# A change to a kernel

A Trainium2 kernel in raw Bass. Each change is traced through the code before it is run; then its result is given, and at the end why.

## The inputs

The reference program's inputs, by name, type and shape:

~~~text
L0_attn_x: float32 [4, 1024, 256]
L0_attn_W_in: float32 [256, 1024]
L0_attn_W_conv: float32 [512, 1, 3]
L0_attn_W_xproj: float32 [512, 96]
L0_attn_W_dt: float32 [64, 512]
L0_attn_b_dt: float32 [512]
L0_attn_W_out: float32 [512, 256]
L0_attn_ln_g: float32 [512]
L0_attn_ln_b: float32 [512]
L0_ffn_input_ids: int32 [2, 128]
L0_ffn_gate_w: float32 [16, 256]
L0_ffn_gate_b: float32 [16]
L0_ffn_w13: float32 [16, 256, 256]
L0_ffn_w2: float32 [16, 256, 128]
L0_ffn_w13_s: float32 [256, 256]
L0_ffn_w2_s: float32 [256, 128]
L1_attn_Wq: float32 [256, 256]
L1_attn_bq: float32 [256]
L1_attn_Wk: float32 [256, 256]
L1_attn_bk: float32 [256]
L1_attn_Wv: float32 [256, 256]
L1_attn_bv: float32 [256]
L1_attn_Wo: float32 [256, 256]
L1_attn_bo: float32 [256]
L1_ffn_Wr: float32 [256, 16]
L1_ffn_br: float32 [16]
L1_ffn_W1: float32 [16, 256, 256]
L1_ffn_b1: float32 [16, 256]
L1_ffn_g1: float32 [16, 256]
L1_ffn_be1: float32 [16, 256]
L1_ffn_W2: float32 [16, 256, 256]
L1_ffn_b2: float32 [16, 256]
~~~

## The kernel

This version passes the check below. Parts that the changes do not touch are left out, as marked.

~~~python
from contextlib import ExitStack
import concourse.bass as bass
import numpy as np
from concourse import mybir
ALU = mybir.AluOpType
ACT = mybir.ActivationFunctionType
AX = mybir.AxisListType
F32 = mybir.dt.float32
F16 = mybir.dt.float16
BF16 = mybir.dt.bfloat16
I32 = mybir.dt.int32
P = 128
D = 256
KD = D // P
B, L = 4, 1024
N = B * L
NT = N // P
TB = L // P
DI, DS, DTR = 512, 16, 64
SM = DTR
CI = DI // P
G = L // 512
EPS = 1e-5
# ... lines 24 to 42 left out
def hold(eng, T):
    eng.sem_inc(T["held"], 1)
def mixer(nc, T, W):
    with ExitStack() as ctx:
        def sb(name, shape, dt=F32):
            return ctx.enter_context(nc.sbuf_tensor("mx_" + name, shape, dt))
        def sem(name):
            return ctx.enter_context(nc.semaphore("mx_" + name))
        ident = T["ident"]
        x1 = T["x1"]
        xin = x1[:, :, :].rearrange("p t d -> p (t d)").rearrange("p (k n) -> p k n", k=KD)
        w_in = sb("w_in", [P, KD, 2 * DI])
# ... lines 55 to 99 left out
        mv = sb("mv", [P, TB, 2])
# ... lines 101 to 141 left out
            def ps(name):
                return pctx.enter_context(nc.psum_tensor("mx_" + name, [P, 512], F32))
# ... lines 144 to 359 left out
            def _(pool):
                pool.wait_ge(y_var_done, 1)
                pool.tensor_tensor(y_rs[:, :], y_var[:, :], T["half"][:, 0:NT], ALU.pow).then_inc(y_rs_done, 1)
        mixer_out(nc, T, ctx, sem, x_res, x1, ident, zs, zsil, yz, yn, yrep, w_out, ln_g, ln_b,
                  res, xo, xoT, stats, mv, x_var, x_rs)
def steps(eng, n, depth, unroll, body):
    first = -(-depth // unroll)
    loops = n // unroll - first
    for s in range(first * unroll):
        body(s, s // unroll, s % unroll, lambda k: 0 <= s - k < n)
    with eng.Fori(first, first + loops) as h:
        for q in range(unroll):
            body(h * unroll + q, h, q, lambda k: True)
    for s in range((first + loops) * unroll, n + depth):
        body(s, s // unroll, s % unroll, lambda k: 0 <= s - k < n)
def mixer_out(nc, T, ctx, sem, x_res, x1, ident, zs, zsil, yz, yn, yrep, w_out, ln_g, ln_b, res, xo, xoT,
# ... lines 376 to 394 left out
    with ExitStack() as pctx, nc.Block() as block:
        pY = [pctx.enter_context(nc.psum_tensor(f"mx_pY{i}", [P, 512], F32)) for i in range(2)]
        pO = [pctx.enter_context(nc.psum_tensor(f"mx_pO{i}", [P, 512], F32)) for i in range(2)]
        pX = [pctx.enter_context(nc.psum_tensor(f"mx_pX{i}", [P, 512], F32)) for i in range(2)]
        pG = pctx.enter_context(nc.psum_tensor("mx_pG", [P, 512], F32))
# ... lines 400 to 551 left out
        def _(sp):
            for i in range(2):
                sp.sem_inc(x1_stored[i], 16)
            def body(s, h, q, on):
                sp.wait_ge(xo_done, (s + 3) * GT)
                sp.dma_start(T["x1_d"].rearrange("(t p) d -> p t d", p=P)[:, bass.ds(s * GT, GT), :],
                             xo[:, q * GT:(q + 1) * GT, :]).then_inc(x1_stored[q], 16)
            steps(sp, NG, 0, 2, body)
            for i in range(2):
                sp.wait_ge(x1_stored[i], 16 * (NG // 2 + 1))
IN0 = 128
# ... lines 563 to 580 left out
class Sems:
    def __init__(self, nc, ctx, prefix):
        self.make = lambda name: ctx.enter_context(nc.semaphore(prefix + name))
        self.made = {}
    def __call__(self, name):
        if name not in self.made:
            self.made[name] = self.make(name)
        return self.made[name]
def experts0(nc, T, n, pre):
    with ExitStack() as ctx:
        S = Sems(nc, ctx, pre)
        sb = lambda name, shape, dt=F32: ctx.enter_context(nc.sbuf_tensor(pre + name, shape, dt))
        xT = [sb(f"xT{i}", [P, KD, P]) for i in range(2)]
        sg = [sb(f"sg{i}", [P, IN0]) for i in range(2)]
        hh = [sb(f"hh{i}", [P, IN0]) for i in range(2)]
        hT = [sb(f"hT{i}", [P, P]) for i in range(2)]
# ... lines 597 to 599 left out
        ident, w13, w2 = T["ident"], T["w13"], T["w2"]
        xT_full, xT_done = S("xT_full"), S("xT_done")
        h_full, sg_done, hh_done = S("h_full"), S("sg_done"), S("hh_done")
        ht_full, ht_done = S("ht_full"), S("ht_done")
        y_full, y_done = S("y_full"), S("y_done")
# ... lines 605 to 607 left out
        with ExitStack() as pctx, nc.Block() as block:
            pX, pH, pHT, pY = ([pctx.enter_context(nc.psum_tensor(f"{pre}{nm}{i}", [P, 512], F32))
                                for i in range(2)] for nm in ("pX", "pH", "pHT", "pY"))
            @block.gpsimd
            def _(pool):
                def body(s, h, q, on):
                    if q % 4 == 0:
                        pool.wait_ge(xT_full, s + 4)
                        hold(pool, T)
                        pool.tensor_copy(ix[q // 4][:, :], T["slot_tok"][:, bass.ds(s, 4)]).then_inc(ix_done, 1)
                        pool.wait_ge(ix_done, h * 2 + q // 4 + 1)
                        hold(pool, T)
                    pool.indirect_dma_start(xg[q][:, :], None, T["x1_d"],
                                            bass.IndirectOffsetOnAxis(ap=ix[q // 4][:, q % 4:q % 4 + 1], axis=0)).then_inc(x_in[q], 16)
                steps(pool, n, 0, 8, body)
            @block.sync
            def _(sp):
                def body(s, h, q, on):
                    sp.wait_ge(y_done, s + 3)
                    sp.dma_start(T["y_d"][bass.ds(s * P, P), :], yo[q % 2][:, :]).then_inc(y_stored[q % 2], 16)
                steps(sp, n, 0, 4, body)
                for i in range(2):
                    sp.wait_ge(y_stored[i], 16 * (n // 2 + 1))
# ... lines 631 to 712 left out
def dispatch(nc, T, K, n_tiles, sigmoid, tok_id, pre):
    with ExitStack() as ctx:
        sb = lambda name, shape, dt=F32: ctx.enter_context(nc.sbuf_tensor(pre + name, shape, dt))
# ... lines 716 to 739 left out
        before = sb("before", [P, n_tiles, E_])
# ... lines 741 to 755 left out
        with ExitStack() as pctx, nc.Block() as block:
            pW, pN, pI = (pctx.enter_context(nc.psum_tensor(pre + nm, [P, 512], F32)) for nm in ("pW", "pN", "pI"))
            @block.scalar
            def _(act):
                act.sem_inc(hw_done, 4)
                if sigmoid:
                    act.activation(score[:, :, :], T["logits"][:, :, :], ACT.Sigmoid).then_inc(exp_done, 1)
                else:
                    act.wait_ge(cent_done, 1)
                    act.activation(work[:, :, :], cand[:, :, :], ACT.Exp).then_inc(exp_done, 1)
                def body(t, h, q, on):
                    act.wait_ge(hi_done, t + 1)
                    act.wait_ge(hot_used, t + 1)
                    hold(act, T)
                    act.activation(oh_hw[q][:, :, :], oh_hi[q][:, :, :], ACT.Identity,
                                   scale=tok_id[:, bass.ds(t, 1)]).then_inc(hw_done, 1)
                steps(act, NT, 0, 4, body)
            @block.vector
            def _(dve):
# ... lines 775 to 798 left out
                for k in range(1, K):
                    src = oh[0] if k <= 1 else cand
# ... lines 801 to 851 left out
                def body(t, h, q, on):
                    dve.wait_ge(hot_used, t + 1)
                    dve.tensor_tensor(oh_lo[q][:, :, :], io4[:, 0:P, 0:K],
                                      lo[:, bass.ds(t, 1), :].broadcast_to([P, P, K]), ALU.is_equal).then_inc(lo_done, 1)
                    dve.wait_ge(hw_done, t + 1)
                    dve.tensor_tensor(oh_hi[q][:, :, :], io4[:, 0:n_tiles, 0:K],
                                      hi[:, bass.ds(t, 1), :].broadcast_to([P, n_tiles, K]), ALU.is_equal).then_inc(hi_done, 1)
# ... lines 859 to 862 left out
            def _(pe):
# ... lines 864 to 868 left out
                def add(t, q, first=False, last=False):
                    pe.wait_ge(lo_done, t + 1)
                    pe.wait_ge(hw_done, t + 5)
                    for k in range(K):
                        mm = pe.matmul(pI[:, 0:n_tiles], oh_lo[q][:, :, k], oh_hw[q][:, :, k],
                                       start=first and k == 0, stop=last and k == K - 1)
# ... lines 875 to 880 left out
                for q in range(4):
                    add(NT - 4 + q, q, last=q == 3)
# ... lines 883 to 893 stand in the diff
        var = [sb(f"var{i}", [P, 4]) for i in range(2)]
        rs = [sb(f"rs{i}", [P, 4]) for i in range(2)]
        xo = [sb(f"xo{i}", [P, D]) for i in range(4)]
        ident = T["ident"]
        own_sem, ix_done, summed = S("own"), S("ix_done"), S("summed")
        y_in = [S(f"y_in{i}") for i in range(4)]
        var_done, rs_done = S("var"), S("rs")
        xo_done, xo_turned, xT_done = S("xo"), S("turned"), S("xT")
        stored = [S(f"stored{i}") for i in range(4)]
        if first:
            xc, sg, hh, hT = ([sb(f"{nm}{i}", [P, w]) for i in range(2)]
                              for nm, w in (("xc", D), ("sg", IN0), ("hh", IN0), ("hT", P)))
            xcT = [sb(f"xcT{i}", [P, KD, P]) for i in range(2)]
            xc_done, xc_turned, xcT_done = S("xc"), S("xc_turned"), S("xcT")
            h_full, sg_done, hh_done = S("h_full"), S("sg"), S("hh")
            hh_turned, hT_done, y_full, y_added = S("hh_turned"), S("hT"), S("y_full"), S("y_added")
# ... lines 910 to 918 stand in the diff
                        if q % 4 == 0:
                            pool.wait_ge(summed, s)
                            hold(pool, T)
                            pool.tensor_copy(ix[q // 4][:, :, :], T["slot_of"][:, bass.ds(s, 4), 0:K]).then_inc(ix_done, 1)
                            pool.wait_ge(ix_done, g + 1)
                        pool.wait_ge(summed, s + 1)
                        hold(pool, T)
                        for k in range(K):
                            pool.indirect_dma_start(yg[q % 4][:, k, :], None, T["y_d"],
                                                    bass.IndirectOffsetOnAxis(ap=ix[q // 4][:, q % 4, k:k + 1], axis=0)
                                                    ).then_inc(y_in[q % 4], 16)
                    if q % 4 == 2 and on(4):
# ... lines 931 to 937 stand in the diff
                dve.sem_inc(xo_done, 8)
# ... lines 939 to 951 stand in the diff
                        g = (q - A) // 4
                        dve.wait_ge(xo_done, t + 1)
# ... lines 954 to 960 stand in the diff
                        for k in range(K):
                            ins = dve.scalar_tensor_tensor(
                                out=sm[r][:, :], in0=yg[r % 4][:, k, :],
                                scalar=T["slot_w"][:, bass.ds(t, 1), k:k + 1].rearrange("p a k -> p (a k)"),
                                in1=src, op0=ALU.mult, op1=ALU.add)
                            src = sm[r][:, :]
                            if k < K - 1:
# ... lines 968 to 971 left out
                        own.step(dve.bn_stats(st[r % 2][:, :], sm[r][:, :]))
# ... lines 973 to 980 stand in the diff
                        dve.wait_ge(stored[r % 4], (h * 2 + g + 1) * 16)
                        if first:
# ... lines 983 to 989 stand in the diff
                    sp.sem_inc(stored[i], 16)
                if first:
                    n = KD * 3 * D
# ... lines 993 to 1001 stand in the diff
                for i in range(4):
                    sp.wait_ge(stored[i], 16 * (NT // 4 + 1))
            if first:
# ... lines 1005 to 1011 stand in the diff
                        if on(0):
                            pe.wait_ge(xc_done, s + 1)
                            pe.wait_ge(xcT_done, s + 1)
                            for k in range(KD):
                                mm = pe.transpose(pC[:, k * P:(k + 1) * P], xc[q % 2][:, k * P:(k + 1) * P], ident[:, :])
                            mm.then_inc(xc_turned, 1)
# ... lines 1018 to 1037 stand in the diff
                            pe.wait_ge(xT_done, t + 1)
# ... lines 1039 to 1045 stand in the diff
                        act.sem_inc(s, n)
                    act.wait_ge(T["x1_in"], 16)
                    def body(s, h, q, on):
                        if on(0):
                            act.wait_ge(xc_turned, s + 1)
                            hold(act, T)
                            act.activation(xc[q % 2][:, :], acc[:, bass.ds(s, 1), :].rearrange("p a d -> p (a d)"),
                                           ACT.Identity).then_inc(xc_done, 1)
                            act.wait_ge(xc_turned, s + 3)
                            act.wait_ge(h_full, s + 1)
                            act.activation(xcT[q % 2][:, :, :].rearrange("p k n -> p (k n)"), pC[:, 0:D],
                                           ACT.Identity).then_inc(xcT_done, 1)
                        if on(1):
# ... lines 1059 to 1075 stand in the diff
H, DH = 16, 16
BL = 32
# ... lines 1078 to 1087 left out
    out, first = [], 0
# ... lines 1089 to 1097 left out
    out, first = [], 0
# ... lines 1099 to 1115 left out
        for r, rho, nh, ns, first in GROUPS:
# ... lines 1117 to 1128 left out
        for r, ns, first in FGROUPS:
# ... lines 1130 to 1138 left out
def rope_tables():
    freq = (1.0 / np.float32(15000.0) ** (np.arange(0, D, 2, dtype=np.float32) / np.float32(D))).astype(np.float32)
# ... lines 1141 to 1244 stand in the diff
        sem = lambda name: ctx.enter_context(nc.semaphore("at_" + name))
        NS = BL // SEG
        HR = B * H
        qk, v = T["qk"], T["v"]
        n0 = NS * N0 * H
        cnt0, cntc, sc = T["w_qkv"][:, 0:n0], T["w_qkv"][:, n0:n0 + NC], T["w_qkv"][:, n0 + NC:n0 + 2 * NC]
# ... lines 1251 to 1279 left out
        with nc.Block() as block:
            @block.sync
            def _(sp):
                for dst, src in ((cnt0[:, :], W["cnt0"]), (cntc[:, :], W["cntc"]), (cntf[:, :], W["cntf"])):
                    sp.dma_start(dst, src).then_inc(tabs, 16)
# ... lines 1285 to 1288 left out
                src = T["far_d"].rearrange("(b n) a h c d -> b h n a (c d)", b=B)
                for b in range(B):
                    sp.dma_start(fq[b * H:(b + 1) * H, :, :, :].rearrange("h (n a) c d -> h n a (c d)", a=2),
                                 src[b]).then_inc(far_in, 16)
# ... lines 1293 to 1302 left out
                sp.dma_start(T["x2b"], T["x2_d"].rearrange("(p i) d -> p i d", i=BL)).then_inc(T["x2_in"], 16)
                sp.wait_ge(fb_in, 16 * B * 2)
            @block.scalar
            def _(act):
                act.wait_ge(e_req, 1)
                act.activation(fs[:, :], fs[:, :], ACT.Exp).then_inc(e_done, 1)
                act.wait_ge(e_req, 2)
                act.activation(fg[:, :, :], fg[:, :, :], ACT.Exp).then_inc(e_done, 1)
                act.activation(s0[:, :, :, :], s0[:, :, :, :], ACT.Exp).then_inc(e_done, 1)
                act.wait_ge(e_req, 3)
                act.activation(sc[:, :], sc[:, :], ACT.Exp).then_inc(e_done, 1)
# ... lines 1314 to 1372 left out
            def _(dve):
# ... lines 1374 to 1473 left out
                def halves(buf, r, rho, nh, ns, first):
                    return buf[:, first // 2:(first + ns * 4 * nh) // 2].rearrange("p (s a h) -> p s a h", s=ns, a=2)
# ... lines 1476 to 1573 left out
def attend_out(nc, T, W):
    with ExitStack() as ctx:
        S = Sems(nc, ctx, "ao_")
        sb = lambda name, shape, dt=F32: ctx.enter_context(nc.sbuf_tensor("ao_" + name, shape, dt))
        w = sb("w", [P, KD, D])
        bias = sb("bias", [P, D])
# ... lines 1580 to 1586 left out
        mv = [sb(f"mv{i}", [P, 2]) for i in range(2)]
        var = [sb(f"var{i}", [P, 1]) for i in range(2)]
        rs = [sb(f"rs{i}", [P, 1]) for i in range(2)]
        o, x2b, x3, ident = T["o"], T["x2b"], T["x1"], T["ident"]
        x2_in, w_in = T["x2_in"], S("w_in")
        oc_done, oT_full, oT_done, y_full, res_done, own_sem = (S("oc"), S("oT_full"), S("oT"), S("y_full"), S("res"), S("own"))
        var_done, rs_done, xo_done, xT_full, xT_done, g_full, lg_done = (S("var"), S("rs"), S("xo"), S("xT_full"),
                                                                       S("xT"), S("g_full"), S("lg"))
        xb_done, x3_done, stored = S("xb"), S("x3"), [S(f"stored{i}") for i in range(2)]
        with ExitStack() as pctx, nc.Block() as block:
            pT, pO, pX, pG = ([pctx.enter_context(nc.psum_tensor(f"ao_{nm}{i}", [P, 512], F32)) for i in range(2)]
# ... lines 1598 to 1605 left out
                def body(s, h, q, on):
                    for dst, src in (((T["w1"], W["W1"]), (T["w2b"], W["W2"]))[q],):
                        sp.dma_start(dst[:, bass.ds(h, 1), :, :], src.rearrange("e (k p) n -> p e k n", p=P)[:, bass.ds(h, 1), :, :]
                                     ).then_inc(T["w1_in"], 16)
                    sp.wait_ge(xo_done, s + 3)
                    sp.dma_start(T["x3_d"].rearrange("(p i) d -> p i d", i=BL)[:, bass.ds(s, 1), :]
                                 .rearrange("p i d -> p (i d)"), xo[q][:, :]).then_inc(stored[q], 16)
# ... lines 1613 to 1619 left out
                def body(s, h, q, on):
                    if on(3):
                        t, r = s - 3, (q - 3) % 2
                        pool.wait_ge(var_done, t + 1)
                        pool.tensor_tensor(rs[r][:, :], var[r][:, :], T["half"][:, 0:1], ALU.pow).then_inc(rs_done, 1)
                    if on(0):
                        pool.wait_ge(res_done, s + 1)
                        hold(pool, T)
                        pool.tensor_tensor(xb[q][:, :], x2b[:, bass.ds(s, 1), :].rearrange("p a d -> p (a d)"),
                                           bias[:, :], ALU.add).then_inc(xb_done, 1)
# ... lines 1630 to 1728 left out
def experts1(nc, T, n, pre):
    with ExitStack() as ctx:
        S = Sems(nc, ctx, pre)
        sb = lambda name, shape, dt=F32: ctx.enter_context(nc.sbuf_tensor(pre + name, shape, dt))
# ... lines 1733 to 1737 left out
        hT = [sb(f"hT{i}", [P, KD, P]) for i in range(2)]
        yo = [sb(f"yo{i}", [P, D]) for i in range(2)]
        st = [sb(f"st{i}", [P, 6]) for i in range(2)]
        mv = [sb(f"mv{i}", [P, 2]) for i in range(2)]
        var = [sb(f"var{i}", [P, 1]) for i in range(2)]
        rs = [sb(f"rs{i}", [P, 1]) for i in range(2)]
        ident, w1, w2, b1, b2, g1, be1 = (T[k] for k in ("ident", "w1", "w2b", "b1", "b2", "g1", "be1"))
        ix_done, xT_full, xT_done, h_full, hb_done = S("ix_done"), S("xT_full"), S("xT_done"), S("h_full"), S("hb_done")
        own_sem, var_done, rs_done, hn_done = S("own"), S("var_done"), S("rs_done"), S("hn_done")
        hT_full, hT_done, y_full, y_done = S("hT_full"), S("hT_done"), S("y_full"), S("y_done")
# ... lines 1748 to 1750 left out
        with ExitStack() as pctx, nc.Block() as block:
            pX, pH, pHT, pY = ([pctx.enter_context(nc.psum_tensor(f"{pre}{nm}{i}", [P, 512], F32))
# ... lines 1753 to 1771 left out
            def _(sp):
                for i in range(2):
                    sp.sem_inc(y_stored[i], 16)
                def body(s, h, q, on):
                    sp.wait_ge(y_done, s + 3)
                    sp.dma_start(T["y_d"][bass.ds(s * P, P), :], yo[q % 2][:, :]).then_inc(y_stored[q % 2], 16)
                steps(sp, n, 0, 4, body)
                for i in range(2):
                    sp.wait_ge(y_stored[i], 16 * (n // 2 + 1))
# ... lines 1781 to 1849 left out
            def _(dve):
# ... lines 1851 to 1855 left out
                def body(s, h, q, on):
                    experts.before(h, q)
                    if on(1):
# ... lines 1859 to 1863 left out
                        dve.tensor_tensor(hb[r][:, :], pH[r][:, 0:D], row(b1, e), ALU.add).then_inc(hb_done, 1)
# ... lines 1865 to 1868 left out
                        dve.tensor_scalar(var[r][:, :], mv[r][:, 1:2], EPS, None, ALU.add).then_inc(var_done, 1)
                        own.close()
                    experts.after(h, q)
                    if on(2):
# ... lines 1873 to 1875 left out
                        dve.tensor_scalar(hn[r][:, :], hb[r][:, :], mv[r][:, 0:1], rs[r][:, 0:1],
                                          ALU.subtract, ALU.mult).then_inc(hn_done, 1)
                    if on(4):
                        t, r = s - 4, q % 2
                        e = experts.of(q, 4)
                        dve.wait_ge(y_full, t + 3)
                        dve.wait_ge(y_stored[r], (h * 4 + (q - 4) // 2 + 1) * 16)
                        dve.tensor_tensor(yo[r][:, :], pY[r][:, 0:D], row(b2, e), ALU.add).then_inc(y_done, 1)
# ... lines 1884 to 1899 left out
def network(nc, W):
    with ExitStack() as ctx:
        def sb(name, shape, dt=F32):
            return ctx.enter_context(nc.sbuf_tensor(name, shape, dt))
        def sem(name):
            return ctx.enter_context(nc.semaphore(name))
# ... lines 1906 to 1908 left out
        R = sb("R", [P, CI * N])
        ident = sb("ident_sb", [P, P])
# ... lines 1911 to 1913 left out
        T = {
            "x1": x, "v": x, "ident": ident, "half": half, "zs": R[:, :].rearrange("p (c n) -> p c n", c=CI),
            "held": sem("held"), "w_ins": sem("ws_in"), "w0_in": sem("w0_in"), "w1_in": sem("w1_in"),
            "rope_in": sem("rope_in"), "x2_in": sem("x2_in"), "w_ns": 32, "w0_n": 32, "w1_n": 16 * (2 * E_ + 4),
            "mixed": dram("mixed", [2, N]), "states": dram("states", [N]),
            "x1_d": dram("x1_d", [N, D]), "x2_d": dram("x2_d", [N, D]), "x3_d": dram("x3_d", [N, D]),
            "y_d": dram("y_d", [SLOTS0 * P, D]),
            "far_d": dram("far_d", [P, 2, H, 3, DH]), "fo_d": dram("fo_d", [B * H, NJ, DH + 2]),
            "w13s": sb("w13s", [P, KD, 2 * IN0]), "w2s": sb("w2s", [P, D]),
# ... lines 1923 to 1929 stand in the diff
            "slot_of": sb("slot_of", [P, NT, 4], I32), "slot_w": sb("slot_w", [P, NT, 4]),
            "c32": {"rev": c32[:, 0:16], "thr": c32[:, 16:48], "iota": c32[:, 48:192]},
# ... lines 1932 to 1936 left out
        T["w_qkv_in"], T["logits_io"], T["x1_in"] = sem("w_qkv_in"), sem("logits_io"), sem("x1_in")
# ... lines 1938 to 1943 left out
            def _(pool):
                pool.memset(half[:, :], -0.5).then_inc(half_done, 1)
                pool.wait_ge(half_done, 1)
        def early_loads(sp):
            for dst, src, s in (
# ... lines 1949 to 1956 left out
                sp.dma_start(dst, src).then_inc(s, 16)
# ... lines 1958 to 1961 left out
            def _(pool):
                pool.sem_clear(stage_sems)
            @block.sync
            def _(sp):
                sp.dma_start(T["logits_d"].rearrange("(t p) e -> p t e", p=P), T["logits"][:, :, :]).then_inc(T["logits_io"], 16)
                sp.wait_ge(T["logits_io"], 16)
                sp.dma_start(T["logits"][:, :, :], T["logits_d"].rearrange("(p i) e -> p i e", i=BL)).then_inc(T["logits_io"], 16)
                sp.wait_ge(T["logits_io"], 32)
                sp.dma_start(x[:, :, :], T["x1_d"].rearrange("(p i) d -> p i d", i=BL)).then_inc(T["x1_in"], 16)
                sp.dma_start(T["w13"], W["w13T"].rearrange("e (k p) n -> p e k n", p=P)).then_inc(T["w0_in"], 16)
                sp.dma_start(T["w2"], W["w2T"].rearrange("e p n -> p e n")).then_inc(T["w0_in"], 16)
        dispatch(nc, T, 4, SLOTS0, True, c32[:, 224:256], "d0_")
        experts0(nc, T, SLOTS0, "e0_")
# ... lines 1975 to 1982 stand in the diff
            T.update({
                "qk": qk, "o": qk[:, :, 0:D], "x2b": qk[:, :, D:2 * D],
                "o_diag": lambda a: bass.AP(flat.tensor, a * H * 2 * D, [flat.ap[0], [2 * D + DH, H], [1, DH]]),
                "prodc": R[:, 0:n_c], "prodf": R[:, n_c:n_c + n_f],
                "far": R[:, n_c + n_f:n_c + n_f + n_far].rearrange("p (a h c d) -> p a h c d", a=2, h=H, c=3),
                "fq": R[0:B * H, n_c + n_f + n_far:n_c + n_f + n_far + NJ * 3 * DH]
# ... lines 1989 to 1995 stand in the diff
            attend_out(nc, T, W)
        T["b1"], T["b2"] = sb("b1", [P, E_, D]), sb("b2", [P, E_, D])
        T["g1"], T["be1"] = sb("g1", [P, KD, E_]), sb("be1", [P, KD, E_])
        T["route_b"] = route_b[1]
        with nc.Block() as block:
            @block.gpsimd
            def _(pool):
                pool.sem_clear(stage_sems)
            @block.sync
            def _(sp):
                for dst, src in ((T["b1"], W["b1"]), (T["b2"], W["b2"])):
                    sp.dma_start(dst[:, :, :].rearrange("p e n -> p (e n)"),
                                 src.rearrange("e n -> (e n)").partition_broadcast(P)).then_inc(T["w1_in"], 16)
                for dst, src in ((T["g1"], W["g1T"]), (T["be1"], W["be1T"])):
                    sp.dma_start(dst[:, :, :], src.rearrange("(k p) e -> p k e", p=P)).then_inc(T["w1_in"], 16)
# ... lines 2011 to 2036 left out
    W = {name: nc.dram_tensor("in_" + name, a.shape, mybir.dt.from_np(a.dtype), kind="ExternalInput").ap()
         for name, a in arrays.items()}
# ... lines 2039 to 2042 left out
~~~

## The check

Each version is built for the chip and then run in the instruction-level simulator with its race detector on. The run must end, and the outputs must be finite and agree with the reference within bounds. A version can fail by a data race, a semaphore race, a deadlock, NaN or inf, wrong values, a read of memory that it has not written, or a refusal by the build. The simulator fills memory that was never written with NaN and refuses most reads of bytes that still belong to an earlier tile.

## Change 1, to the kernel above

~~~diff
--- before.py
+++ after.py
@@ -883,11 +883,26 @@
 def combine(nc, T, K, acc, out_rows, first, pre):
     LAG = 7
     A = 3 if first else 0
+    X = A + LAG + 1
     with ExitStack() as ctx:
         sb = lambda name, shape, dt=F32: ctx.enter_context(nc.sbuf_tensor(pre + name, shape, dt))
         S = Sems(nc, ctx, pre)
         ix = [sb(f"ix{i}", [P, 4, K], I32) for i in range(2)]
-        yg = [sb(f"yg{i}", [P, K, D]) for i in range(4)]
+        if first:
+            area = T["area"]
+            yg = [area[:, i * K * D:(i + 1) * K * D].rearrange("p (k d) -> p k d", k=K) for i in range(4)]
+            raw, tc_, ts_ = ([area[:, (4 * K + 4 * j + 2 * i) * D:(4 * K + 4 * j + 2 * i + 2) * D] for i in range(2)]
+                             for j in range(3))
+            lhs = [area[:, (4 * K + 12 + i) * D:(4 * K + 13 + i) * D].rearrange("p (k n) -> p k n", k=KD) for i in range(2)]
+            w = T["w_qkv"][:, 0:KD * 3 * D].rearrange("p (k n) -> p k n", k=KD)
+            bias = T["w_qkv"][:, KD * 3 * D:(KD + 1) * 3 * D]
+            qk, v, cs = T["qk"], T["v"], T["rope"]
+            qk_full, v_full, raw_done, v_done = S("qk_full"), S("v_full"), S("raw_done"), S("v_done")
+            ts_done, rot0, rot_done = S("ts_done"), S("rot0"), S("rot_done")
+            ts0, rot1 = S("ts0"), S("rot1")
+            halves = lambda ap: ap.rearrange("p (a h n) -> p a h n", a=2, h=2)
+        else:
+            yg = [sb(f"yg{i}", [P, K, D]) for i in range(4)]
         sm = [sb(f"sm{i}", [P, D]) for i in range(8)]
         st = [sb(f"st{i}", [P, 6]) for i in range(2)]
         mv = sb("mv", [P, 8, 2])
@@ -910,9 +925,12 @@
         with ExitStack() as pctx, nc.Block() as block:
             ps = lambda nm, n: [pctx.enter_context(nc.psum_tensor(f"{pre}{nm}{i}", [P, 512], F32)) for i in range(n)]
             if first:
-                (pX,), (pC,), pH, pHT, pY = ps("pX", 1), ps("pC", 1), ps("pH", 2), ps("pHT", 2), ps("pY", 2)
+                (pX,), (pC,), pQ = ps("pX", 1), ps("pC", 1), ps("pQ", 2)
+                (pH,), (pHT,), (pY,), (pV,) = (ps(nm, 1) for nm in ("pH", "pHT", "pY", "pV"))
             @block.gpsimd
             def _(pool):
+                if first:
+                    pool.sem_inc(ts_done, 2)
                 def body(s, h, q, on):
                     g = h * 2 + q // 4
                     if on(0):
@@ -931,7 +949,19 @@
                         pool.wait_ge(var_done, g)
                         r = (q // 4 - 1) % 2
                         pool.tensor_tensor(rs[r][:, :], var[r][:, :], T["half"][:, 0:4], ALU.pow).then_inc(rs_done, 1)
-                steps(pool, NT, LAG, 8, body)
+                    if first and on(X + 3):
+                        t, r = s - X - 3, (q - X - 3) % 2
+                        pool.wait_ge(T["rope_in"], T["rope_n"])
+                        pool.wait_ge(raw_done, t + 3)
+                        pool.wait_ge(rot_done, t + 1)
+                        hold(pool, T)
+                        x, o = halves(raw[r]), halves(ts_[r])
+                        sin = cs[:, bass.ds(t, 1), 1, :].broadcast_to([P, 2, D // 2])
+                        pool.tensor_tensor(o[:, :, 0, :], x[:, :, 1, :], sin, ALU.mult).then_inc(ts0, 1)
+                        pool.tensor_tensor(o[:, :, 1, :], x[:, :, 0, :], sin, ALU.mult).then_inc(ts_done, 1)
+                        pool.wait_ge(ts0, t + 1)
+                        pool.wait_ge(ts_done, t + 3)
+                steps(pool, NT, X + 3 if first else LAG, 8, body)
             @block.vector
             def _(dve):
                 dve.sem_inc(summed, 4)
@@ -939,13 +969,39 @@
                 if first:
                     dve.sem_inc(hh_done, 2)
                     dve.sem_inc(y_added, 2)
+                    for sm_ in (raw_done, v_done, rot0, rot_done):
+                        dve.sem_inc(sm_, 2)
                     dve.wait_ge(T["x1_in"], 16)
                 def body(s, h, q, on):
                     if first and on(1):
                         t, r = s - 1, (q - 1) % 2
                         dve.wait_ge(sg_done, t + 3)
                         dve.wait_ge(hh_turned, t + 1)
-                        dve.tensor_tensor(hh[r][:, :], sg[r][:, :], pH[r][:, IN0:2 * IN0], ALU.mult).then_inc(hh_done, 1)
+                        dve.tensor_tensor(hh[r][:, :], sg[r][:, :], pH[:, IN0:2 * IN0], ALU.mult).then_inc(hh_done, 1)
+                    if first and on(X + 4):
+                        t, r = s - X - 4, (q - X - 4) % 2
+                        dve.wait_ge(T["rope_in"], T["rope_n"])
+                        dve.wait_ge(raw_done, t + 3)
+                        dve.wait_ge(rot_done, t + 1)
+                        cos = cs[:, bass.ds(t, 1), 0, :].broadcast_to([P, 4, D // 2])
+                        dve.tensor_tensor(tc_[r].rearrange("p (a n) -> p a n", a=4),
+                                          raw[r].rearrange("p (a n) -> p a n", a=4), cos, ALU.mult).then_inc(rot0, 1)
+                        dve.wait_ge(rot0, t + 3)
+                        dve.wait_ge(ts_done, t + 3)
+                        o = qk[:, bass.ds(t, 1), :].rearrange("p b (a h n) -> p (b a) h n", a=2, h=2)
+                        c, x = halves(tc_[r]), halves(ts_[r])
+                        dve.tensor_tensor(o[:, :, 0, :], c[:, :, 0, :], x[:, :, 0, :], ALU.subtract).then_inc(rot1, 1)
+                        dve.tensor_tensor(o[:, :, 1, :], c[:, :, 1, :], x[:, :, 1, :], ALU.add).then_inc(rot_done, 1)
+                    if first and on(X + 2):
+                        t, r = s - X - 2, (q - X - 2) % 2
+                        dve.wait_ge(T["w_qkv_in"], 32)
+                        dve.wait_ge(qk_full, t + 3)
+                        dve.wait_ge(rot0, t + 1)
+                        dve.wait_ge(ts_done, t + 1)
+                        dve.tensor_tensor(raw[r], pQ[r][:, :], bias[:, 0:2 * D], ALU.add).then_inc(raw_done, 1)
+                        dve.wait_ge(v_full, t + 3)
+                        dve.tensor_tensor(v[:, bass.ds(t, 1), :].rearrange("p a d -> p (a d)"), pV[:, 0:D],
+                                          bias[:, 2 * D:3 * D], ALU.add).then_inc(v_done, 1)
                     if on(A):
                         t, r = s - A, (q - A) % 8
                         own = Chain(dve, own_sem, t, K + 1)
@@ -954,7 +1010,7 @@
                         src = acc[:, bass.ds(t, 1), :].rearrange("p a d -> p (a d)")
                         if first:
                             dve.wait_ge(y_full, t + 3)
-                            dve.tensor_tensor(sm[r][:, :], pY[r % 2][:, 0:D], src, ALU.add).then_inc(y_added, 1)
+                            dve.tensor_tensor(sm[r][:, :], pY[:, 0:D], src, ALU.add).then_inc(y_added, 1)
                             dve.wait_ge(y_added, t + 3)
                             src = sm[r][:, :]
                         dve.wait_ge(y_in[r % 4], (h * 2 + g + 1) * 16 * K)
@@ -973,8 +1029,8 @@
                         hold(dve, T)
                         own.step(dve.bn_aggr(mv[:, r, :], st[r % 2][:, :]))
                         if r % 4 == 3:
-                            v = r // 4
-                            dve.tensor_scalar(var[v][:, :], mv[:, v * 4:v * 4 + 4, 1], EPS, None, ALU.add).then_inc(var_done, 1)
+                            n = r // 4
+                            dve.tensor_scalar(var[n][:, :], mv[:, n * 4:n * 4 + 4, 1], EPS, None, ALU.add).then_inc(var_done, 1)
                     if on(A + LAG):
                         t, r, g = s - A - LAG, (q - A - LAG) % 8, (q - A - LAG) // 4
                         dve.wait_ge(rs_done, h * 2 + g + 1)
@@ -983,7 +1039,11 @@
                             dve.wait_ge(xo_turned, t + 1)
                         dve.tensor_scalar(xo[r % 4][:, :], sm[r][:, :], mv[:, r, 0:1], rs[r // 4][:, r % 4:r % 4 + 1],
                                           ALU.subtract, ALU.mult).then_inc(xo_done, 1)
-                steps(dve, NT, A + LAG, 8, body)
+                steps(dve, NT, X + 4 if first else A + LAG, 8, body)
+                if first:
+                    dve.wait_ge(rot1, BL)
+                    dve.wait_ge(v_done, BL + 2)
+                    dve.wait_ge(rot_done, BL + 2)
             @block.sync
             def _(sp):
                 for i in range(4):
@@ -993,9 +1053,9 @@
                     sp.dma_start(T["w_qkv"][:, 0:n].rearrange("p (k n) -> p k n", k=KD), T["w_qkv_d"].rearrange("(k p) n -> p k n", p=P)
                                  ).then_inc(T["w_qkv_in"], 16)
                     sp.dma_start(T["w_qkv"][:, n:n + 3 * D], T["b_qkv_d"].partition_broadcast(P)).then_inc(T["w_qkv_in"], 16)
+                    for i in range(0, BL, 8):
+                        sp.dma_start(T["rope"][:, i:i + 8, :, :], T["rope_d"][:, i:i + 8, :, :]).then_inc(T["rope_in"], 16)
                 def body(s, h, q, on):
-                    if first:
-                        sp.dma_start(T["rope"][:, bass.ds(s, 1), :, :], T["rope_d"][:, bass.ds(s, 1), :, :]).then_inc(T["rope_in"], 16)
                     sp.wait_ge(xo_done, s + 9)
                     sp.dma_start(out_rows(s), xo[q][:, :]).then_inc(stored[q], 16)
                 steps(sp, NT, 0, 4, body)
@@ -1005,7 +1065,7 @@
                 @block.tensor
                 def _(pe):
                     pe.sem_inc(xo_turned, 4)
-                    for s in (xc_turned, h_full, hh_turned, y_full):
+                    for s in (xc_turned, h_full, hh_turned, y_full, qk_full, v_full):
                         pe.sem_inc(s, 2)
                     pe.wait_ge(T["w_ins"], T["w_ns"])
                     def body(s, h, q, on):
@@ -1018,20 +1078,20 @@
                         if on(1):
                             t, r = s - 1, (q - 1) % 2
                             pe.wait_ge(xcT_done, t + 2)
-                            pe.wait_ge(hh_done, t + 1)
+                            pe.wait_ge(hh_done, t + 2)
                             for k in range(KD):
-                                mm = pe.matmul(pH[r][:, 0:D], xcT[r][:, k, :], T["w13s"][:, k, :], start=k == 0, stop=k == KD - 1)
+                                mm = pe.matmul(pH[:, 0:D], xcT[r][:, k, :], T["w13s"][:, k, :], start=k == 0, stop=k == KD - 1)
                             mm.then_inc(h_full, 1)
                         if on(2):
                             t, r = s - 2, q % 2
                             pe.wait_ge(hh_done, t + 3)
-                            pe.wait_ge(hT_done, t + 1)
-                            pe.transpose(pHT[r][:, 0:P], hh[r][:, :], ident[:, :]).then_inc(hh_turned, 1)
+                            pe.wait_ge(hT_done, t + 2)
+                            pe.transpose(pHT[:, 0:P], hh[r][:, :], ident[:, :]).then_inc(hh_turned, 1)
                         if on(3):
                             t, r = s - 3, (q - 3) % 2
                             pe.wait_ge(hT_done, t + 3)
-                            pe.wait_ge(y_added, t + 1)
-                            pe.matmul(pY[r][:, 0:D], hT[r][:, :], T["w2s"][:, :], start=True, stop=True).then_inc(y_full, 1)
+                            pe.wait_ge(y_added, t + 2)
+                            pe.matmul(pY[:, 0:D], hT[r][:, :], T["w2s"][:, :], start=True, stop=True).then_inc(y_full, 1)
                         if on(A + LAG + 1):
                             t, r = s - A - LAG - 1, (q - A - LAG - 1) % 4
                             pe.wait_ge(xo_done, t + 9)
@@ -1039,7 +1099,19 @@
                             for k in range(KD):
                                 mm = pe.transpose(pX[:, k * P:(k + 1) * P], xo[r][:, k * P:(k + 1) * P], ident[:, :])
                             mm.then_inc(xo_turned, 1)
-                    steps(pe, NT, A + LAG + 1, 4, body)
+                        if on(X + 1):
+                            t, r = s - X - 1, (q - X - 1) % 2
+                            pe.wait_ge(T["w_qkv_in"], 32)
+                            pe.wait_ge(xT_done, t + 2)
+                            pe.wait_ge(raw_done, t + 1)
+                            for k in range(KD):
+                                mm = pe.matmul(pQ[r][:, :], lhs[r][:, k, :], w[:, k, 0:2 * D], start=k == 0, stop=k == KD - 1)
+                            mm.then_inc(qk_full, 1)
+                            pe.wait_ge(v_done, t + 2)
+                            for k in range(KD):
+                                mm = pe.matmul(pV[:, 0:D], lhs[r][:, k, :], w[:, k, 2 * D:3 * D], start=k == 0, stop=k == KD - 1)
+                            mm.then_inc(v_full, 1)
+                    steps(pe, NT, X + 1, 4, body)
                 @block.scalar
                 def _(act):
                     for s, n in ((xcT_done, 1), (sg_done, 2), (hT_done, 2), (xT_done, 1)):
@@ -1059,17 +1131,18 @@
                             t, r = s - 1, (q - 1) % 2
                             act.wait_ge(h_full, t + 3)
                             act.wait_ge(hh_done, t + 1)
-                            act.activation(sg[r][:, :], pH[r][:, 0:IN0], ACT.Silu).then_inc(sg_done, 1)
+                            act.activation(sg[r][:, :], pH[:, 0:IN0], ACT.Silu).then_inc(sg_done, 1)
                         if on(2):
                             t, r = s - 2, q % 2
                             act.wait_ge(hh_turned, t + 3)
                             act.wait_ge(y_full, t + 1)
-                            act.activation(hT[r][:, :], pHT[r][:, 0:P], ACT.Identity).then_inc(hT_done, 1)
+                            act.activation(hT[r][:, :], pHT[:, 0:P], ACT.Identity).then_inc(hT_done, 1)
                         if on(A + LAG + 1):
                             t, r = s - A - LAG - 1, (q - A - LAG - 1) % 2
                             act.wait_ge(xo_turned, t + 5)
+                            act.wait_ge(v_full, t + 1)
                             hold(act, T)
-                            act.activation(T["x2T"][:, :, bass.ds(t * P, P)],
+                            act.activation(lhs[r][:, :, :],
                                            pX[:, 0:D].rearrange("p (k n) -> p k n", k=KD), ACT.Identity).then_inc(xT_done, 1)
                     steps(act, NT, A + LAG + 1, 4, body)
                     act.wait_ge(xT_done, NT + 1)
@@ -1141,104 +1214,6 @@
     ang = np.arange(L, dtype=np.float32)[:, None] * freq[None, :]
     both = np.stack([np.cos(ang), np.sin(ang)], 1).astype(np.float32)
     return np.tile(both.reshape(L // BL, BL, 2, D // 2), (B, 1, 1, 1)).copy()
-def project_qkv(nc, T, W):
-    with ExitStack() as ctx:
-        S = Sems(nc, ctx, "qkv_")
-        sb = lambda name, shape, dt=F32: ctx.enter_context(nc.sbuf_tensor("qkv_" + name, shape, dt))
-        w = T["w_qkv"][:, 0:KD * 3 * D].rearrange("p (k n) -> p k n", k=KD)
-        bias = T["w_qkv"][:, KD * 3 * D:(KD + 1) * 3 * D]
-        lhs = [sb(f"lhs{i}", [P, KD, P]) for i in range(2)]
-        raw = [sb(f"raw{i}", [P, 2 * D]) for i in range(2)]
-        tc_ = [sb(f"tc{i}", [P, 2 * D]) for i in range(2)]
-        ts_ = [sb(f"ts{i}", [P, 2 * D]) for i in range(2)]
-        x2T, qk, v, cs = T["x2T"], T["qk"], T["v"], T["rope"]
-        w_in, lhs_done, qk_full, v_full = T["w_qkv_in"], S("lhs_done"), S("qk_full"), S("v_full")
-        raw_done, v_done, tc_done, ts_done, rot0, rot_done = (S("raw_done"), S("v_done"), S("tc_done"),
-                                                              S("ts_done"), S("rot0"), S("rot_done"))
-        xv = x2T.rearrange("p k (b i) -> p k b i", i=BL)
-        halves = lambda ap: ap.rearrange("p (a h n) -> p a h n", a=2, h=2)
-        with ExitStack() as pctx, nc.Block() as block:
-            pQ, pV = ([pctx.enter_context(nc.psum_tensor(f"qkv_{nm}{i}", [P, 512], F32)) for i in range(2)]
-                      for nm in ("pQ", "pV"))
-            @block.scalar
-            def _(act):
-                def body(s, h, q, on):
-                    if on(0):
-                        act.wait_ge(v_full, s + 1)
-                        hold(act, T)
-                        act.activation(lhs[q][:, :, :], x2T[:, :, bass.ds(s * P, P)],
-                                       ACT.Identity).then_inc(lhs_done, 1)
-                steps(act, BL, 2, 2, body)
-            @block.tensor
-            def _(pe):
-                pe.sem_inc(qk_full, 2)
-                pe.sem_inc(v_full, 2)
-                pe.wait_ge(w_in, 32)
-                def body(s, h, q, on):
-                    if on(1):
-                        t, r = s - 1, (q - 1) % 2
-                        pe.wait_ge(lhs_done, t + 1)
-                        pe.wait_ge(raw_done, t + 1)
-                        for k in range(KD):
-                            mm = pe.matmul(pQ[r][:, :], lhs[r][:, k, :], w[:, k, 0:2 * D], start=k == 0, stop=k == KD - 1)
-                        mm.then_inc(qk_full, 1)
-                        pe.wait_ge(v_done, t + 1)
-                        for k in range(KD):
-                            mm = pe.matmul(pV[r][:, 0:D], lhs[r][:, k, :], w[:, k, 2 * D:3 * D], start=k == 0, stop=k == KD - 1)
-                        mm.then_inc(v_full, 1)
-                steps(pe, BL, 2, 2, body)
-            @block.gpsimd
-            def _(pool):
-                pool.sem_inc(ts_done, 2)
-                pool.wait_ge(T["rope_in"], 16 * BL)
-                def body(s, h, q, on):
-                    if on(2):
-                        t = s - 2
-                        pool.wait_ge(raw_done, t + 3)
-                        pool.wait_ge(rot_done, t + 1)
-                        hold(pool, T)
-                        x, o = halves(raw[q][:, :]), halves(ts_[q][:, :])
-                        sin = cs[:, bass.ds(t, 1), 1, :].broadcast_to([P, 2, D // 2])
-                        pool.tensor_tensor(o[:, :, 0, :], x[:, :, 1, :], sin, ALU.mult).then_inc(S("ts0"), 1)
-                        pool.tensor_tensor(o[:, :, 1, :], x[:, :, 0, :], sin, ALU.mult).then_inc(ts_done, 1)
-                        pool.wait_ge(S("ts0"), t + 1)
-                        pool.wait_ge(ts_done, t + 3)
-                steps(pool, BL, 2, 2, body)
-            @block.vector
-            def _(dve):
-                dve.sem_inc(raw_done, 2)
-                dve.sem_inc(v_done, 2)
-                dve.sem_inc(rot0, 2)
-                dve.sem_inc(rot_done, 2)
-                dve.wait_ge(w_in, 32)
-                dve.wait_ge(T["rope_in"], 16 * BL)
-                def body(s, h, q, on):
-                    if on(2):
-                        t = s - 2
-                        dve.wait_ge(qk_full, t + 3)
-                        dve.wait_ge(rot0, t + 1)
-                        dve.wait_ge(ts_done, t + 1)
-                        dve.tensor_tensor(raw[q][:, :], pQ[q][:, :], bias[:, 0:2 * D], ALU.add).then_inc(raw_done, 1)
-                        dve.wait_ge(v_full, t + 3)
-                        dve.tensor_tensor(v[:, bass.ds(t, 1), :].rearrange("p a d -> p (a d)"), pV[q][:, 0:D],
-                                          bias[:, 2 * D:3 * D], ALU.add).then_inc(v_done, 1)
-                    if on(3):
-                        t, q = s - 3, (q - 3) % 2
-                        dve.wait_ge(raw_done, t + 3)
-                        dve.wait_ge(rot_done, t + 1)
-                        cos = cs[:, bass.ds(t, 1), 0, :].broadcast_to([P, 4, D // 2])
-                        dve.tensor_tensor(tc_[q][:, :].rearrange("p (a n) -> p a n", a=4),
-                                          raw[q][:, :].rearrange("p (a n) -> p a n", a=4), cos, ALU.mult).then_inc(rot0, 1)
-                        dve.wait_ge(rot0, t + 3)
-                        dve.wait_ge(ts_done, t + 3)
-                        o = qk[:, bass.ds(t, 1), :].rearrange("p b (a h n) -> p (b a) h n", a=2, h=2)
-                        c, x = halves(tc_[q][:, :]), halves(ts_[q][:, :])
-                        dve.tensor_tensor(o[:, :, 0, :], c[:, :, 0, :], x[:, :, 0, :], ALU.subtract).then_inc(S("rot1"), 1)
-                        dve.tensor_tensor(o[:, :, 1, :], c[:, :, 1, :], x[:, :, 1, :], ALU.add).then_inc(rot_done, 1)
-                steps(dve, BL, 3, 2, body)
-                dve.wait_ge(S("rot1"), BL)
-                dve.wait_ge(v_done, BL + 2)
-                dve.wait_ge(rot_done, BL + 2)
 def attend(nc, T, W):
     with ExitStack() as ctx:
         sb = lambda name, shape, dt=F32: ctx.enter_context(nc.sbuf_tensor("at_" + name, shape, dt))
@@ -1923,7 +1898,7 @@
             "w_gate": sb("w_gate", [P, KD, E_]), "w_route": sb("w_route", [P, KD, E_]),
             "w13": R[:, 0:E_ * KD * 2 * IN0].rearrange("p (e k n) -> p e k n", e=E_, k=KD),
             "w2": R[:, E_ * KD * 2 * IN0:E_ * KD * 2 * IN0 + E_ * D].rearrange("p (e n) -> p e n", e=E_),
-            "x2T": R[:, 0:KD * N].rearrange("p (k n) -> p k n", k=KD),
+            "area": R[:, 0:KD * N], "rope_n": 16 * BL // 8,
             "rope": R[:, KD * N:KD * N + BL * D].rearrange("p (t a n) -> p t a n", t=BL, a=2),
             "logits": sb("logits", [P, NT, E_]),
             "tile_exp": sb("tile_exp", [1, 2 * (SLOTS0 // 8 + 1)], I32), "slot_tok": sb("slot_tok", [P, SLOTS0], I32),
@@ -1975,8 +1950,6 @@
         T.update({"rope_d": W["rope"], "w_qkv_d": W["wqkvT"], "b_qkv_d": W["bqkv"]})
         with ExitStack() as actx:
             T["w_qkv"] = actx.enter_context(nc.sbuf_tensor("w_qkv", [P, (KD + 1) * 3 * D], F32))
-            x2_rows = T["x2_d"].rearrange("(p i) d -> p i d", i=BL)
-            combine(nc, T, 4, x, lambda s: x2_rows[:, bass.ds(s, 1), :].rearrange("p i d -> p (i d)"), True, "c0_")
             qk = actx.enter_context(nc.sbuf_tensor("qk", [P, BL, 2 * D], F32))
             flat = qk[:, :, :].rearrange("p t n -> p (t n)")
             n_c, n_f, n_far = NC * DH, NF * DH, 2 * H * 3 * DH
@@ -1989,7 +1962,8 @@
                 .rearrange("p (j c d) -> p j c d", j=NJ, c=3),
                 "prodp": R[:, n_c + n_f + n_far + NJ * 3 * DH:],
             })
-            project_qkv(nc, T, W)
+            x2_rows = T["x2_d"].rearrange("(p i) d -> p i d", i=BL)
+            combine(nc, T, 4, x, lambda s: x2_rows[:, bass.ds(s, 1), :].rearrange("p i d -> p (i d)"), True, "c0_")
             attend(nc, T, W)
             T["w1"] = R[:, 0:E_ * KD * D].rearrange("p (e k n) -> p e k n", e=E_, k=KD)
             T["w2b"] = R[:, E_ * KD * D:2 * E_ * KD * D].rearrange("p (e k n) -> p e k n", e=E_, k=KD)
~~~

### Trace

1. The diff, hunk by hunk.
   - `combine` head: X = A+LAG+1. With `first`, `yg`, `raw`, `tc_`, `ts_` and `lhs` become slices of `T["area"]`, and semaphores qk_full to rot1 are added.
   - PSUM: pQ has two banks; pH, pHT, pY, pV, pX and pC have one each.
   - Pool: a sin stage at X+3, with ts_done preset by 2.
   - DVE: four presets, a rotation stage at X+4, a bias stage at X+2, single pH/pY, and `v` renamed `n` for var.
   - SP: four rope DMAs replace 32.
   - PE: thresholds for pH, pHT and pY rise by one; a QKV stage is added at X+1.
   - ACT: xT goes to `lhs` behind a v_full wait.
   - `project_qkv` is removed with its waits; "x2T" becomes "area", rope_n is added, and `qk` is allocated before `combine`.

2. Layout of `area`. It is R[:, 0:8192] in fp32 columns. K=4, so yg takes 4*4*256 = 4096. raw, tc_ and ts_ start at (16+4j+2i)*256; the last (j=2, i=1) covers 6656 to 7168. lhs covers 7168 to 7680. Nothing overlaps, and rope starts at 8192 and ends at 16384 = CI*N. w13/w2, the previous owners of R, are read in the experts block, which ends before this one. In `attend`, prodc and its neighbours come after this block. The regions hold.

3. Space. PSUM: 1+1+2+1+1+1+1 = 8 banks, each tensor 512 fp32, exactly the eight available. SBUF: qk (64 KiB) now lives beside the c0_ tiles: sm 8, xo 4, xc 2, sg 1, hh 1, hT 1, xcT 2, about 19 KiB. The removed stage held lhs 2, raw 4, tc 4, ts 4 = 14 KiB beside qk. Growth over that point is about 5 KiB. The large printed tenants are R 64, x 32, qk 64, w_qkv 9, c0_ 19, w13s/w2s 3, near 191 KiB before small tables, against about 208. Some allocations are left out, so the total is not formed exactly, but no refusal follows.

4. Names. Does a new local hide an outer one? The DVE body reads `v` as closure; the var store now uses `n`, so `v` is not made local. `x`, `o`, `c` are assigned before use. The `w` in the generator for xc, sg, hh, hT has its own scope. With first=False every new branch short-circuits, and yg is allocated by `sb`. T["qk"] is set by `T.update` before the call. All resolve.

5. Rope and weights. Four DMAs of 8 tiles add 64; rope_n = 16*32//8 = 64, the full sum, so no partial completion meets it. w_qkv_in is waited at 32 by both PE and DVE, for two DMAs. Pool and DVE each wait for rope_in before reading cs.

6. Loop helper, n=32. Pool depth 14, unroll 8: first=2, dynamic s 16..31, tail to 45. DVE depth 15: first=2, tail to 46. PE depth 12, unroll 4: first=3, dynamic 12..31, tail to 43. Every depth is at most first*unroll, so `on` is truly true inside. Parities follow s because unrolls are even. The rs block keeps `on(4)`: its last trip is s=34, g=8, eight var groups; the longer tail at s=38 is off.

7. Single pH, pHT, pY. pH(t) waits hh_done >= t+2. Preset is 2, so t=0 passes; t=1 needs 3, which is hh(0); t=31 needs hh(30). hh(t) itself waited sg_done >= t+3, thus both readers of the bank are finished, and ACT and DVE never read it together. pHT(t) waits hT_done >= t+2, hence hT(t-1). pY(t) waits y_added >= t+2, hence add(t-1). Each bank is released before rewriting.

8. QKV buffers. qk(t) into pQ[t%2] waits raw_done >= t+1: raw(t-2). pV(t) waits v_done >= t+2: v(t-1). lhs[t%2] is written after v_full >= t+1: the v matmul of t-2; its qk matmul is earlier on PE, and the Trainium skill (TensorE) says matmuls complete in program order. PE reads lhs after xT_done >= t+2, preset 1, so xT(t). pX(t) waits xT_done >= t+1, hence xT(t-1).

9. Rotation buffers. raw(t) waits rot0 >= t+1 and ts_done >= t+1, releasing tile t-2 from DVE and Pool. ts_done rides only on the second Pool op; can the first still be reading? Per the Trainium skill (GPSIMD), each core finishes its share of N before N+1, and completion joins all eight cores, so the second's completion covers the first. The second does not read the first's output. ts_(t) waits rot_done >= t+1 and raw_done >= t+3. tc_ is written after rot_done(t-2) and read after rot0 >= t+3. The final rot1, v_done and rot_done waits drain the stage.

10. v aliases acc (both x). v(t) is written at DVE step t+13. ACT's read of acc(t) precedes xc_done, xc_turned, h_full, and so on to v_full(t). DVE's own read of acc(t) is behind `dve.wait_ge(y_added, t + 3)`. The slot is dead by then; later tiles use other slots.

11. Is there a cycle? PE step s, in order: turn xc(s); pH(s-1) needs hh(s-2), DVE step s-1; hh transpose(s-2) needs hT(s-3), ACT step s-1; y(s-3) needs add(s-4), DVE step s-1; xo turn(s-11) needs xo from DVE step s-1; QKV(s-12) needs xT from ACT step s-1, raw(s-14) from DVE step s-1, then v(s-13) from DVE step s.
   That last is the tight one. DVE step s before v(s-13): hh(s-1) needs sg(s-1), which needs pH(s-1), earlier in PE step s; rot(s-15) needs ts(s-15), Pool step s-1; v_full(s-13) is PE step s-1. With s=13: v_done >= 3 for t=1 is met by v(0). No cycle there.

12. Pool step s-1 may wait on var. At Pool s=6, var_done >= 1 needs DVE step 6's add stage; rot at DVE step s needs Pool step s-1 only, whose var came from DVE step s-1. Gather(s) needs the sum of s-4 if `summed` is raised per tile as its preset of 4 indicates; the increment is in left-out lines and untouched. ACT xT(s-11) needs turn(s-11) in PE step s and v_full of t-2, PE step s-1. xo at DVE step s needs turn(s-14). In the tail, t=31: v_full 34 from PE s=43, raw at DVE s=44, sin at Pool s=45, rotation at DVE s=46. All trips end.

13. Legality. DVE adds take one PSUM input and SBUF bias, to SBUF fp32; Pool touches only SBUF; the qk matmul has 512 fp32 columns, one bank. raw's halves give n=128, matching D//2. Every read byte of raw, tc_, ts_, lhs and qk has a writer for its tile.

14. Weighing. No fault was found. The riskiest access is the single pV rewrite with its same-step dependency on DVE; `pe.wait_ge(v_done, t + 2)` orders it, and the DVE stage order keeps it live. What remains is the SBUF total and the left-out lines. The forecast is a pass.

Verdict before the run: it passes the check (chance of passing: 85 in 100).

### Result

The version passed the check.

## Why change 1 passed

A near version failed with a data race:

~~~text
PsumBankConflict: PSUM bank conflict (core 0): PE WRITE(c0_pH0) and the earlier DVE READ(c0_pH0) both use PSUM bank 4, partitions 0-31, and nothing orders them: the earlier instruction is DVE instruction #700 and engine PE is only synchronized with DVE instructions through #699.
Prior Instruction I-3892 : DVE TensorTensor wait:S[c0_hh_turned]>=1 out=[dt.float32@c0_hh0_set:[[128, 128], [1, 128]]] in=[dt.float32@c0_sg0_set:[[128, 128], [1, 128]], dt.float32@c0_pH0_set+128:[[512, 128], [1, 128]]] op=AluOpType.mult  update:S[c0_hh]++1
[cut]
~~~

From that version to this one (the hunks that bear on the fault; 2 others are left out):

~~~diff
--- before.py
+++ after.py
@@ -927,6 +927,5 @@
             if first:
                 (pX,), (pC,), pQ = ps("pX", 1), ps("pC", 1), ps("pQ", 2)
-                pair = lambda nm: [bank[:, i * D:(i + 1) * D] for bank in ps(nm, 1) for i in range(2)]
-                pH, pHT, pY, pV = pair("pH"), pair("pHT"), pair("pY"), pair("pV")
+                (pH,), (pHT,), (pY,), (pV,) = (ps(nm, 1) for nm in ("pH", "pHT", "pY", "pV"))
             @block.gpsimd
             def _(pool):
@@ -979,5 +978,29 @@
                         dve.wait_ge(sg_done, t + 3)
                         dve.wait_ge(hh_turned, t + 1)
-                        dve.tensor_tensor(hh[r][:, :], sg[r][:, :], pH[r][:, IN0:2 * IN0], ALU.mult).then_inc(hh_done, 1)
+                        dve.tensor_tensor(hh[r][:, :], sg[r][:, :], pH[:, IN0:2 * IN0], ALU.mult).then_inc(hh_done, 1)
+                    if first and on(X + 4):
+                        t, r = s - X - 4, (q - X - 4) % 2
+                        dve.wait_ge(T["rope_in"], T["rope_n"])
+                        dve.wait_ge(raw_done, t + 3)
+                        dve.wait_ge(rot_done, t + 1)
+                        cos = cs[:, bass.ds(t, 1), 0, :].broadcast_to([P, 4, D // 2])
+                        dve.tensor_tensor(tc_[r].rearrange("p (a n) -> p a n", a=4),
+                                          raw[r].rearrange("p (a n) -> p a n", a=4), cos, ALU.mult).then_inc(rot0, 1)
+                        dve.wait_ge(rot0, t + 3)
+                        dve.wait_ge(ts_done, t + 3)
+                        o = qk[:, bass.ds(t, 1), :].rearrange("p b (a h n) -> p (b a) h n", a=2, h=2)
+                        c, x = halves(tc_[r]), halves(ts_[r])
+                        dve.tensor_tensor(o[:, :, 0, :], c[:, :, 0, :], x[:, :, 0, :], ALU.subtract).then_inc(rot1, 1)
+                        dve.tensor_tensor(o[:, :, 1, :], c[:, :, 1, :], x[:, :, 1, :], ALU.add).then_inc(rot_done, 1)
+                    if first and on(X + 2):
+                        t, r = s - X - 2, (q - X - 2) % 2
+                        dve.wait_ge(T["w_qkv_in"], 32)
+                        dve.wait_ge(qk_full, t + 3)
+                        dve.wait_ge(rot0, t + 1)
+                        dve.wait_ge(ts_done, t + 1)
+                        dve.tensor_tensor(raw[r], pQ[r][:, :], bias[:, 0:2 * D], ALU.add).then_inc(raw_done, 1)
+                        dve.wait_ge(v_full, t + 3)
+                        dve.tensor_tensor(v[:, bass.ds(t, 1), :].rearrange("p a d -> p (a d)"), pV[:, 0:D],
+                                          bias[:, 2 * D:3 * D], ALU.add).then_inc(v_done, 1)
                     if on(A):
                         t, r = s - A, (q - A) % 8
@@ -1080,18 +1079,18 @@
                             t, r = s - 1, (q - 1) % 2
                             pe.wait_ge(xcT_done, t + 2)
-                            pe.wait_ge(hh_done, t + 1)
+                            pe.wait_ge(hh_done, t + 2)
                             for k in range(KD):
-                                mm = pe.matmul(pH[r][:, 0:D], xcT[r][:, k, :], T["w13s"][:, k, :], start=k == 0, stop=k == KD - 1)
+                                mm = pe.matmul(pH[:, 0:D], xcT[r][:, k, :], T["w13s"][:, k, :], start=k == 0, stop=k == KD - 1)
                             mm.then_inc(h_full, 1)
                         if on(2):
                             t, r = s - 2, q % 2
                             pe.wait_ge(hh_done, t + 3)
-                            pe.wait_ge(hT_done, t + 1)
-                            pe.transpose(pHT[r][:, 0:P], hh[r][:, :], ident[:, :]).then_inc(hh_turned, 1)
+                            pe.wait_ge(hT_done, t + 2)
+                            pe.transpose(pHT[:, 0:P], hh[r][:, :], ident[:, :]).then_inc(hh_turned, 1)
                         if on(3):
                             t, r = s - 3, (q - 3) % 2
                             pe.wait_ge(hT_done, t + 3)
-                            pe.wait_ge(y_added, t + 1)
-                            pe.matmul(pY[r][:, 0:D], hT[r][:, :], T["w2s"][:, :], start=True, stop=True).then_inc(y_full, 1)
+                            pe.wait_ge(y_added, t + 2)
+                            pe.matmul(pY[:, 0:D], hT[r][:, :], T["w2s"][:, :], start=True, stop=True).then_inc(y_full, 1)
                         if on(A + LAG + 1):
                             t, r = s - A - LAG - 1, (q - A - LAG - 1) % 4
@@ -1109,7 +1108,7 @@
                                 mm = pe.matmul(pQ[r][:, :], lhs[r][:, k, :], w[:, k, 0:2 * D], start=k == 0, stop=k == KD - 1)
                             mm.then_inc(qk_full, 1)
-                            pe.wait_ge(v_done, t + 1)
+                            pe.wait_ge(v_done, t + 2)
                             for k in range(KD):
-                                mm = pe.matmul(pV[r][:, 0:D], lhs[r][:, k, :], w[:, k, 2 * D:3 * D], start=k == 0, stop=k == KD - 1)
+                                mm = pe.matmul(pV[:, 0:D], lhs[r][:, k, :], w[:, k, 2 * D:3 * D], start=k == 0, stop=k == KD - 1)
                             mm.then_inc(v_full, 1)
                     steps(pe, NT, X + 1, 4, body)
@@ -1133,10 +1132,10 @@
                             act.wait_ge(h_full, t + 3)
                             act.wait_ge(hh_done, t + 1)
-                            act.activation(sg[r][:, :], pH[r][:, 0:IN0], ACT.Silu).then_inc(sg_done, 1)
+                            act.activation(sg[r][:, :], pH[:, 0:IN0], ACT.Silu).then_inc(sg_done, 1)
                         if on(2):
                             t, r = s - 2, q % 2
                             act.wait_ge(hh_turned, t + 3)
                             act.wait_ge(y_full, t + 1)
-                            act.activation(hT[r][:, :], pHT[r][:, 0:P], ACT.Identity).then_inc(hT_done, 1)
+                            act.activation(hT[r][:, :], pHT[:, 0:P], ACT.Identity).then_inc(hT_done, 1)
                         if on(A + LAG + 1):
                             t, r = s - A - LAG - 1, (q - A - LAG - 1) % 2
~~~

The easiest place to break was the bank under pH. In the near version `pair` put two halves in one bank. PE kept `pe.wait_ge(hh_done, t + 1)`, which frees only the half used two tiles earlier.

The message names DVE instruction #700, waiting `c0_hh_turned` >= 1. That is the multiply of tile 0, reading from column 128 of c0_pH0. The PE write it meets is likely tile 1's matmul into the other half. Its wait asks `hh_done` >= 2, which `dve.sem_inc(hh_done, 2)` meets alone, so PE is synchronized only through #699.

The rule comes from the message and from the Trainium skill's PSUM page: two engines conflict by bank and 32-partition quadrant, and disjoint columns do not help. On a chip that overlap would raise `PSUM_COLLISION` (not run).

This version gives pH one tensor and asks `pe.wait_ge(hh_done, t + 2)`. Tile 1 then needs 3, which only the multiply of tile 0 supplies. That multiply waits `sg_done` >= t + 3, so ACT's read of the bank has ended too. pHT, pY and pV get the same one-tile-later waits on `hT_done`, `y_added` and `v_done`. The old t + 1 was sound in the original kernel because pH[0] and pH[1] were separate banks.

The trace in hindsight. The forecast was right. Step 7 decided it: for tile 1, `hh_done` must reach 3, so hh(0) is done before PE rewrites the bank, and both readers are covered. Step 8 does the same for pV, and step 11 shows that the stricter waits form no cycle: v(s-13) comes in DVE step s, and what precedes it needs only earlier work. Step 12 rested on left-out lines for `summed`, and step 3 could not form the whole SBUF total. The pass settles both for this build and simulator run. Step 14 called pV the riskiest access; the near run reported pH first, a bank that step 7 had already closed.

To carry over. When two alternating PSUM buffers are folded into one bank, check that each writer waits for the previous tile's readers, not those of two tiles back, even where the columns are disjoint; then check that the tighter waits close no cycle.
